# A change to a kernel

A Trainium2 kernel in Tile for eight cores. Each change is traced through the code before it is run; then its result is given, and at the end why.

## The reference

~~~python
import numpy as np
import jax
import jax.numpy as jnp
def _softmax(x, axis=-1):
    return jax.nn.softmax(x, axis=axis)
def _gelu(x):
    return jax.nn.gelu(x, approximate=True)
def _silu(x):
    return jax.nn.silu(x)
def _sigmoid(x):
    return jax.nn.sigmoid(x)
def _layernorm(x, axis=-1, eps=1e-05):
    m = jnp.mean(x, axis=axis, keepdims=True)
    v = jnp.var(x, axis=axis, keepdims=True)
    return (x - m) / jnp.sqrt(v + eps)
def _scatter_add(tgt, idx, src, axis=0):
    return tgt.at[idx].add(src)
def _segment_sum(src, seg, n):
    return jax.ops.segment_sum(src, seg, n)
kernel_name = 'mk_seq_preln_d1_jaxref_r8_290538'
def setup_float32(seed: int=0):
    np.random.seed(seed)
    _w = jnp.asarray
    def _L0_attn_setup():
        import jax, jax.numpy as jnp
        import numpy as np
        NUM_HEADS = 16
        EPS = 1e-06
        def _split_heads(t, h):
            b, s, d = t.shape
            return t.reshape(b, s, h, d // h).transpose(0, 2, 1, 3)
        key = jax.random.key(0)
        ks = jax.random.split(key, 6)
        b, s, d = (4, 512, 128)
        scale = 1.0 / np.sqrt(d)
        return {'x': jax.random.normal(ks[0], (b, s, d), dtype=jnp.float32), 'wq': jax.random.normal(ks[1], (d, d), dtype=jnp.float32) * scale, 'wk': jax.random.normal(ks[2], (d, d), dtype=jnp.float32) * scale, 'wv': jax.random.normal(ks[3], (d, d), dtype=jnp.float32) * scale, 'wo': jax.random.normal(ks[4], (d, d), dtype=jnp.float32) * scale, 'bo': jnp.zeros((d,), dtype=jnp.float32)}
    _L0_attn_in = _L0_attn_setup()
    def _L0_ffn_setup():
        import jax, jax.numpy as jnp
        import numpy as np
        S, B, H, F, E, K = (256, 2, 128, 256, 8, 2)
        def _moe_forward(hidden_states, router_w, w1, b1, w2, b2):
            s, b, h = hidden_states.shape
            T = s * b
            x = hidden_states.reshape(T, h)
            logits = jnp.einsum('th,eh->te', x, router_w)
            topk_logits, topk_idx = jax.lax.top_k(logits, K)
            probs = jax.nn.softmax(topk_logits, axis=-1)
            combine = jnp.zeros((T, E), dtype=x.dtype)
            combine = combine.at[jnp.arange(T)[:, None], topk_idx].add(probs.astype(x.dtype))
            hmid = jnp.einsum('th,efh->etf', x, w1) + b1[:, None, :]
            hmid = jax.nn.gelu(hmid, approximate=False)
            y = jnp.einsum('etf,ehf->eth', hmid, w2) + b2[:, None, :]
            out = jnp.einsum('eth,te->th', y, combine)
            return out.reshape(s, b, h)
        key = jax.random.key(0)
        ks = jax.random.split(key, 6)
        std = 0.02
        return {'hidden_states': jax.random.normal(ks[0], (S, B, H), dtype=jnp.float32), 'router_w': jax.random.normal(ks[1], (E, H), dtype=jnp.float32) * std, 'w1': jax.random.normal(ks[2], (E, F, H), dtype=jnp.float32) * (1.0 / np.sqrt(H)), 'b1': jnp.zeros((E, F), dtype=jnp.float32), 'w2': jax.random.normal(ks[3], (E, H, F), dtype=jnp.float32) * (1.0 / np.sqrt(F)), 'b2': jnp.zeros((E, H), dtype=jnp.float32)}
    _L0_ffn_in = _L0_ffn_setup()
    _d = {'L0_attn_x': _L0_attn_in['x'], 'L0_attn_wq': _L0_attn_in['wq'], 'L0_attn_wk': _L0_attn_in['wk'], 'L0_attn_wv': _L0_attn_in['wv'], 'L0_attn_wo': _L0_attn_in['wo'], 'L0_attn_bo': _L0_attn_in['bo'], 'L0_ffn_router_w': _L0_ffn_in['router_w'], 'L0_ffn_w1': _L0_ffn_in['w1'], 'L0_ffn_b1': _L0_ffn_in['b1'], 'L0_ffn_w2': _L0_ffn_in['w2'], 'L0_ffn_b2': _L0_ffn_in['b2']}
    _x0 = _d['L0_attn_x']
    _d['L0_attn_x'] = jax.random.normal(jax.random.fold_in(jax.random.key(0), 1), (4, 1024, 128), dtype=_x0.dtype)
    del _x0
    return _d
def reference_float32(L0_attn_x, L0_attn_wq, L0_attn_wk, L0_attn_wv, L0_attn_wo, L0_attn_bo, L0_ffn_router_w, L0_ffn_w1, L0_ffn_b1, L0_ffn_w2, L0_ffn_b2):
    def _L0_attn_ref(x, wq, wk, wv, wo, bo):
        import jax, jax.numpy as jnp
        import numpy as np
        NUM_HEADS = 16
        EPS = 1e-06
        def _split_heads(t, h):
            b, s, d = t.shape
            return t.reshape(b, s, h, d // h).transpose(0, 2, 1, 3)
        h = NUM_HEADS
        q = _split_heads(x @ wq.T, h)
        k = _split_heads(x @ wk.T, h)
        v = _split_heads(x @ wv.T, h)
        qf = jax.nn.elu(q) + 1.0
        kf = jax.nn.elu(k) + 1.0
        k_sum = jnp.sum(kf, axis=-2)
        denom = jnp.sum(qf * k_sum[:, :, None, :], axis=-1, keepdims=True) + EPS
        kv = jnp.einsum('bhsd,bhse->bhde', kf, v)
        q_kv = jnp.einsum('bhsd,bhde->bhse', qf, kv)
        out = q_kv / denom
        b, _, s, dh = out.shape
        out = out.transpose(0, 2, 1, 3).reshape(b, s, h * dh)
        return out @ wo.T + bo
    def _L0_ffn_ref(hidden_states, router_w, w1, b1, w2, b2):
        import jax, jax.numpy as jnp
        import numpy as np
        S, B, H, F, E, K = (256, 2, 128, 256, 8, 2)
        def _moe_forward(hidden_states, router_w, w1, b1, w2, b2):
            s, b, h = hidden_states.shape
            T = s * b
            x = hidden_states.reshape(T, h)
            logits = jnp.einsum('th,eh->te', x, router_w)
            topk_logits, topk_idx = jax.lax.top_k(logits, K)
            probs = jax.nn.softmax(topk_logits, axis=-1)
            combine = jnp.zeros((T, E), dtype=x.dtype)
            combine = combine.at[jnp.arange(T)[:, None], topk_idx].add(probs.astype(x.dtype))
            hmid = jnp.einsum('th,efh->etf', x, w1) + b1[:, None, :]
            hmid = jax.nn.gelu(hmid, approximate=False)
            y = jnp.einsum('etf,ehf->eth', hmid, w2) + b2[:, None, :]
            out = jnp.einsum('eth,te->th', y, combine)
            return out.reshape(s, b, h)
        return _moe_forward(hidden_states, router_w, w1, b1, w2, b2)
    x = L0_attn_x
    x = x + _L0_attn_ref(_layernorm(x, axis=-1), L0_attn_wq, L0_attn_wk, L0_attn_wv, L0_attn_wo, L0_attn_bo)
    x = x + _L0_ffn_ref(_layernorm(x, axis=-1), L0_ffn_router_w, L0_ffn_w1, L0_ffn_b1, L0_ffn_w2, L0_ffn_b2)
    return x
_drawn_inputs = setup_float32
def setup_float32(seed=0):
    import zlib
    import numpy as np
    out = dict(_drawn_inputs(seed))
    spreads = {'L0_attn_bo': (0.0, 0.1), 'L0_ffn_b1': (0.0, 0.1), 'L0_ffn_b2': (0.0, 0.1)}
    factors = {}
    for name, (base, spread) in spreads.items():
        noise = np.random.default_rng([zlib.crc32(name.encode()), seed]).standard_normal(out[name].shape)
        drawn = base * np.exp(spread * noise) if base else spread * noise
        out[name] = jnp.asarray(drawn.astype(out[name].dtype))
    for name, factor in factors.items():
        out[name] = (out[name] * factor).astype(out[name].dtype)
    return out
def setup_inputs():
    return {k: jnp.asarray(v).astype(jnp.bfloat16) for k, v in setup_float32(0).items()}
def reference(**inputs):
    out = reference_float32(**{k: v.astype(jnp.float32) for k, v in inputs.items()})
    return jax.tree.map(lambda v: v.astype(jnp.bfloat16), out)
~~~

## The kernel

This version passes the check below.

~~~python
from concourse import mybir, bass
from concourse.replica_groups import get_cc_xor_peer_info
BF = mybir.dt.bfloat16
F32 = mybir.dt.float32
ACT = mybir.ActivationFunctionType
ALU = mybir.AluOpType
ENG = mybir.EngineType
def input_shard_spec():
    return {"L0_attn_x": (("core_a", "core_b"), None, None)}
def kernel(tc, ins, outs):
    nc = tc.nc
    out = outs[0]
    x = ins["L0_attn_x"]
    mult, add, sub, vmax, vmin = ALU.mult, ALU.add, ALU.subtract, ALU.max, ALU.min
    peh = nc.tensor.partition_id() % 2
    dvh = nc.vector.partition_id() % 2
    poh = nc.gpsimd.partition_id() % 2
    with (
        tc.sbuf_pool(name="const", bufs=1) as cp,
        tc.sbuf_pool(name="work", bufs=1) as wp,
        tc.sbuf_pool(name="gel", bufs=5) as gp,
        tc.psum_pool(name="psm", bufs=1) as pm,
    ):
        ov = out.rearrange("b s h -> (b s) h").rearrange("(b p a c) h -> p a b c h", b=4, a=2, c=4)
        every = wp.tile([128, 2, 4, 4, 128], BF, name="every")
        ob = wp.tile([128, 4, 128], BF, name="ob")
        w1T = wp.tile([128, 16, 128], BF, name="w1T")
        w2T = wp.tile([128, 16, 128], BF, name="w2T")
        xm = wp.tile([128, 512], BF, name="xm")
        cB = wp.tile([128, 512], BF, name="cB")
        at = wp.tile([128, 512], BF, name="at")
        wT = wp.tile([128, 3, 128], BF, name="wT")
        cx = wp.tile([128, 32, 16], BF, name="cx")
        rdyn = wp.tile([128, 2], BF, name="rdyn")
        rdyn2 = wp.tile([128, 2], BF, name="rdyn2")
        order_region = tc.manual_schedule(engines={ENG.PE, ENG.DVE, ENG.Activation, ENG.Pool})
        order_region.__enter__()
        with tc.psum_pool(name="psa", bufs=1) as pa:
            xq = [wp.tile([128, 4, 128], BF, name=f"xq{k}") for k in (0, 1)]
            xv = x[0, :, :].rearrange("(p c) h -> p c h", c=8)
            wn = wp.tile([128, 4, 128], BF, name="wn")
            for k in (0, 1):
                nc.sync.dma_start(out=xq[k][:], in_=xv[:, 4 * k:4 * k + 4, :])
            nc.sync.dma_start(out=wn[:, 0, :], in_=ins["L0_attn_wk"][:, :])
            nc.scalar.add_instruction(mybir.InstLoadActFuncSet(
                name=nc.get_next_instruction_name(), act_func_set_id=6,
                engine=ENG.Activation, ins=[], outs=[]))
            for i, n in ((1, "wq"), (2, "wv"), (3, "wo")):
                nc.sync.dma_start(out=wn[:, i, :], in_=ins["L0_attn_" + n][:, :])
            w1n = wp.tile([128, 16, 128], BF, name="w1n")
            nc.sync.dma_start(out=w1n[:], in_=ins["L0_ffn_w1"][:, :, :].rearrange("e (q c) h -> (e q) c h", c=16))
            b1 = wp.tile([128, 16], BF, name="b1")
            nc.sync.dma_start(out=b1[:], in_=ins["L0_ffn_b1"][:, :].rearrange("e (q c) -> (e q) c", c=16))
            bo_col = wp.tile([128, 1], BF, name="bo_col")
            nc.sync.dma_start(out=bo_col[:], in_=ins["L0_attn_bo"][:].rearrange("(p o) -> p o", o=1))
            w2n = wp.tile([128, 8, 256], BF, name="w2n")
            rwn = wp.tile([128, 128], BF, name="rwn")
            nc.vector.memset(rwn[:], 0.0)
            nc.sync.dma_start(out=rwn[0:8, :], in_=ins["L0_ffn_router_w"][:, :])
            b2n = wp.tile([128, 128], BF, name="b2n")
            nc.vector.memset(b2n[:], 0.0)
            nc.sync.dma_start(out=b2n[0:8, :], in_=ins["L0_ffn_b2"][:, :])
            nc.sync.dma_start(out=w2n[:], in_=ins["L0_ffn_w2"][:, :, :].rearrange("e h f -> h e f"))
            bo_b = wp.tile([128, 128], BF, name="bo_b")
            nc.sync.dma_start(out=bo_b[:], in_=ins["L0_attn_bo"][:].rearrange("(o p) -> o p", o=1).to_broadcast([128, 128]))
            ones = cp.tile([128, 256], BF, name="ones")
            nc.vector.memset(ones[:], 1.0)
            mean = cp.tile([128, 1], BF, name="mean")
            nc.vector.memset(mean[:], 1.0 / 128)
            eps5 = cp.tile([128, 1], F32, name="eps5")
            nc.vector.memset(eps5[:], 1e-5)
            eps6 = cp.tile([128, 1], F32, name="eps6")
            nc.vector.memset(eps6[:], 1e-6)
            onesz = cp.tile([128, 128], BF, name="onesz")
            nc.vector.memset(onesz[:], 1.0)
            nc.vector.memset(onesz[:, 0:1], 0.0)
            ksb = wp.tile([128, 128], BF, name="ksb")
            e0 = cp.tile([128, 128], BF, name="e0")
            r0 = wp.tile([128, 128], BF, name="r0")
            nc.vector.memset(r0[:, 0:1], 0.0)
            def diagm(name, off, dia, n=128, eng=None):
                t = cp.tile([n, n], BF, name=name)
                (eng or nc.gpsimd).memset(t[:], off)
                def fin():
                    nc.gpsimd.affine_select(out=t[:], in_=t[:], compare_op=ALU.not_equal, fill=dia,
                                            base=0, pattern=[[-1, n]], channel_multiplier=1)
                return t, fin
            def band(t, n, width, chan):
                nc.gpsimd.affine_select(out=t[:], in_=t[:], compare_op=ALU.is_ge, fill=0.0,
                                        base=0, pattern=[[1, n]], channel_multiplier=-chan)
                nc.gpsimd.affine_select(out=t[:], in_=t[:], compare_op=ALU.is_ge, fill=0.0,
                                        base=width - 1, pattern=[[-1, n]], channel_multiplier=chan)
            ident, f_ident = diagm("ident", 0.0, 1.0)
            f_ident()
            cen, f_cen = diagm("cen", -1.0 / 128, 127.0 / 128, eng=nc.vector)
            nident, f_nident = diagm("nident", 0.0, -1.0, eng=nc.vector)
            m16 = cp.tile([128, 16], BF, name="m16")
            nc.vector.memset(m16[:], 1.0)
            nc.vector.memset(rdyn[:, bass.ds(dvh, 1)], 0.0)
            selE = cp.tile([128, 128], BF, name="selE")
            f_cen()
            f_nident()
            nc.gpsimd.memset(rdyn2[:, bass.ds(poh, 1)], 0.0)
            nc.gpsimd.affine_select(out=m16[:], in_=m16[:], compare_op=ALU.is_ge, fill=0.0,
                                    base=0, pattern=[[-8, 16]], channel_multiplier=1)
            nc.gpsimd.affine_select(out=m16[:], in_=m16[:], compare_op=ALU.is_ge, fill=0.0,
                                    base=7, pattern=[[8, 16]], channel_multiplier=-1)
            mask = cp.tile([128, 16, 8], BF, name="mask")
            nc.gpsimd.tensor_copy(out=mask[:], in_=m16[:].unsqueeze(2).to_broadcast([128, 16, 8]))
            maskf = mask[:].rearrange("p a b -> p (a b)")
            nc.gpsimd.memset(selE[:], 1.0 / 16)
            band(selE, 128, 16, 16)
            wu = pm.tile([128, 256], F32, name="wu", tag="o1")
            def warm(n):
                for _ in range(n):
                    nc.tensor.matmul(wu[:], ones[:, 0:128], ones[:], start=True, stop=True)
            nc.tensor.matmul(wu[:, 0:128], ones[:, 0:128], ones[:, bass.ds(peh * 128, 128)], start=True, stop=True)
            warm(2)
            def nudge():
                nc.tensor.matmul(wu[:, 0:64], ones[:, 0:128], ones[:, 0:64], start=True, stop=True)
            st = wp.tile([128, 8, 6], F32, name="st")
            mv = wp.tile([128, 8, 2], F32, name="mv")
            lv = wp.tile([128, 8], F32, name="lv")
            rs = wp.tile([128, 8], F32, name="rs")
            def loc(h, t):
                g = h if t < 4 else 1 - h
                return xq[(t % 4) // 2][:, bass.ds(g + t % 2 * 2, 1), :].rearrange("p a b -> p (a b)")
            def stats(g):
                def ag(j):
                    nc.vector.bn_aggr(out=mv[:, j, :], in_=st[:, j, :])
                for i in range(4):
                    j = 4 * g + i
                    nc.vector.bn_stats(out=st[:, j, :], in_=loc(dvh, j))
                    if i:
                        ag(j - 1)
                ag(4 * g + 3)
            def rstd(g):
                s = slice(4 * g, 4 * g + 4)
                nc.scalar.activation(out=lv[:, s], in_=mv[:, s, 1], func=ACT.Ln, bias=eps5[:], scale=1.0)
                nc.scalar.activation(out=rs[:, s], in_=lv[:, s], func=ACT.Exp, scale=-0.5)
            xT = wp.tile([128, 2, 512], BF, name="xT")
            xTps = []
            def xtrans(g, tiles):
                if len(xTps) == g:
                    xTps.append(pa.tile([128, 512], BF, name="xTp", tag=f"c{g}"))
                for i in tiles:
                    nc.tensor.transpose(xTps[g][:, i * 128:(i + 1) * 128], loc(peh, 4 * g + i), ident[:])
            krs = []
            def kraw(g):
                kp = pa.tile([128, 4, 128], F32, name="kp", tag=f"c{2 + g}")
                for i in range(4):
                    nc.tensor.matmul(kp[:, i, :], xT[:, g, i * 128:(i + 1) * 128], wT[:, 0, :], start=True, stop=True)
                krs.append(kp)
            xs = wp.tile([128, 8, 128], BF, name="xs")
            w10 = wp.tile([128, 16], BF, name="w10")
            def xscale(g):
                h2 = poh if g == 0 else 1 - poh
                for k in (0, 1):
                    s2 = slice(4 * g + 2 * k, 4 * g + 2 * k + 2)
                    nc.gpsimd.tensor_tensor(out=xs[:, s2, :], in0=xq[k][:].rearrange("p (j g) h -> p j g h", g=2)[:, :, bass.ds(h2, 1), :].rearrange("p j g h -> p j (g h)"),
                                            in1=rs[:, s2].unsqueeze(2).to_broadcast([128, 2, 128]), op=mult)
            ks = wp.tile([128, 2, 512], BF, name="ks")
            ke = wp.tile([128, 2, 512], BF, name="ke")
            kA = wp.tile([128, 8, 128], BF, name="kA")
            kB = wp.tile([128, 8, 128], BF, name="kB")
            def kscale(g):
                nc.vector.tensor_tensor(out=ks[:, g, :].rearrange("p (a b) -> p a b", a=4), in0=krs[g][:],
                                        in1=rs[:, 4 * g:4 * g + 4].unsqueeze(2).to_broadcast([128, 4, 128]), op=mult)
            def kexp(g):
                nc.scalar.activation(out=ke[:, g, :], in_=ks[:, g, :], func=ACT.Exp)
            def flat(t, g):
                return t[:, 4 * g:4 * g + 4, :].rearrange("p a b -> p (a b)")
            def krelu(g):
                nc.vector.tensor_scalar(out=flat(kB, g), in0=ks[:, g, :], scalar1=0.0, scalar2=None, op0=vmax)
            def kmin(g):
                nc.vector.tensor_scalar(out=flat(kA, g), in0=ke[:, g, :], scalar1=1.0, scalar2=None, op0=vmin)
            def gmm(g, src, first=False, last=False):
                for j in range(4 * g, 4 * g + 4):
                    f, l = first and j % 4 == 0, last and j % 4 == 3
                    nc.tensor.matmul(ksm, src[:, j, :], ones[:, 0:1], start=f, stop=l, skip_group_check=True)
                    nc.tensor.matmul(gT, xs[:, j, :], src[:, j, :], start=False, stop=l, skip_group_check=True)
            w1p = {}
            def w1trans(g, tag, tiles=range(4)):
                if g not in w1p:
                    w1p[g] = pm.tile([128, 4, 128], F32, name="w1p", tag=tag)
                t = w1p[g]
                for i in tiles:
                    c = 4 * g + i
                    nc.tensor.matmul(t[:, i, :], w1n[:, c, :], ident[:], start=True, stop=False)
                    nc.tensor.matmul(t[:, i, :], w10[:, c:c + 1].to_broadcast([128, 128]), nident[:], start=False, stop=True)
            def w1evac(g):
                nc.scalar.copy(out=w1T[:, 4 * g:4 * g + 4, :], in_=w1p[g][:])
            def w2trans(g, pool, tag, tiles=range(8), t=None):
                if t is None:
                    t = pool.tile([128, 8, 128], BF, name="w2p", tag=tag)
                for i in tiles:
                    nc.tensor.transpose(t[:, i, :], w2n[:, :, 8 * g + i::16], ident[:])
                return t
            def w2evac(g, t, lo_=0, hi_=8):
                nc.vector.tensor_copy(out=w2T[:, 8 * g + lo_:8 * g + hi_, :], in_=t[:, lo_:hi_, :])
            wTp = pm.tile([128, 4, 128], BF, name="wTp", tag="o0")
            wTr = wp.tile([128, 4, 128], BF, name="wTr")
            stats(0)
            stats(1)
            xtrans(0, (0, 1))
            warm(1)
            nc.tensor.transpose(wTp[:, 0, :], wn[:, 0, :], ident[:])
            nc.scalar.copy(out=wTr[:, 0, :], in_=wTp[:, 0, :])
            xtrans(0, (2, 3))
            warm(1)
            nc.scalar.copy(out=xT[:, 0, :], in_=xTps[0][:])
            wkc = pm.tile([128, 128], F32, name="wkc", tag="m0")
            nc.tensor.matmul(wkc[:], cen[:], wTr[:, 0, :], start=True, stop=True)
            nc.scalar.copy(out=wT[:, 0, :], in_=wkc[:])
            rstd(0)
            xscale(0)
            xtrans(1, range(4))
            nc.scalar.copy(out=xT[:, 1, :], in_=xTps[1][:])
            nudge()
            kraw(0)
            for i in (1, 2, 3):
                nc.tensor.transpose(wTp[:, i, :], wn[:, i, :], ident[:])
            rstd(1)
            nc.scalar.copy(out=wTr[:, 1:4, :], in_=wTp[:, 1:4, :])
            nc.gpsimd.tensor_copy(out=w10[:], in_=w1n[:, :, 0])
            nc.gpsimd.tensor_tensor(out=w1n[:, :, 0], in0=b1[:], in1=w10[:], op=add)
            xscale(1)
            nc.gpsimd.memset(e0[:], 0.0)
            nc.gpsimd.memset(e0[:, 0:1], 1.0 / 128)
            hident, f_hident = diagm("hident", 0.0, 0.5)
            f_hident()
            xb = wp.tile([128, 4, 128], F32, name="xb")
            for k in (0, 1):
                nc.gpsimd.tensor_tensor(out=xb[:, 2 * k:2 * k + 2, :], in0=xq[k][:].rearrange("p (j g) h -> p j g h", g=2)[:, :, bass.ds(poh, 1), :].rearrange("p j g h -> p j (g h)"),
                                        in1=bo_b[:].unsqueeze(1).to_broadcast([128, 2, 128]), op=add)
            kscale(0)
            warm(1)
            kraw(1)
            kexp(0)
            krelu(0)
            x2s = []
            def x2pre(a):
                s = slice(a * 256, (a + 1) * 256)
                x2 = pa.tile([128, 256], F32, name="x2", tag=f"c{a}")
                nc.tensor.matmul(x2[:], cen[:], xT[:, 0, s], start=True, stop=False)
                x2s.append(x2)
            def x2bo(a):
                nc.tensor.matmul(x2s[a][:], cen[:], bo_col[:].to_broadcast([128, 256]), start=False, stop=False)
            x2pre(0)
            x2pre(1)
            xsTp = pa.tile([128, 512], BF, name="xsTp", tag="c2")
            for j in range(4):
                nc.tensor.transpose(xsTp[:, j * 128:(j + 1) * 128], xs[:, j, :], ident[:])
            rwT = wp.tile([128, 8], BF, name="rwT")
            rwc = wp.tile([128, 2, 8], BF, name="rwc")
            rwm = wp.tile([128, 2, 8], BF, name="rwm")
            wocT = wp.tile([128, 128], BF, name="wocT")
            b2e = wp.tile([128, 128], BF, name="b2e")
            misc = pm.tile([128, 312], F32, name="misc", tag="o0")
            lg = misc[:, 280:312].rearrange("p (a b) -> p a b", a=4)
            wqc = pm.tile([128, 2, 128], F32, name="wqc", tag="m1")
            nc.tensor.matmul(misc[:, 256:264], rwn[:], ident[:, 0:8], start=True, stop=True)
            nc.tensor.matmul(wqc[:].rearrange("p a b -> p (a b)"), cen[:],
                             wTr[:, 1:3, :].rearrange("p a b -> p (a b)"), start=True, stop=True)
            nc.scalar.copy(out=rwT[:], in_=misc[:, 256:264])
            nc.scalar.copy(out=wT[:, 1:3, :], in_=wqc[:])
            gtk = pm.tile([128, 129], F32, name="gT", tag="m0")
            gT, ksm = gtk[:, 0:128], gtk[:, 128:129]
            kscale(1)
            gmm(0, kB, first=True)
            kexp(1)
            xsT = wp.tile([128, 512], BF, name="xsT")
            nc.vector.tensor_copy(out=xsT[:], in_=xsTp[:])
            nc.tensor.matmul(misc[:, 264:272], cen[:], rwT[:], start=True, stop=True)
            w1trans(0, "o1")
            nc.scalar.copy(out=rwc[:, 0, :], in_=misc[:, 264:272])
            krelu(1)
            kmin(0)
            qps = []
            for a in (0, 1):
                qp = pa.tile([128, 256], F32, name="qp", tag=f"c{3 - a}")
                nc.tensor.matmul(qp[:], wT[:, 1, :], xsT[:, a * 256:(a + 1) * 256], start=True, stop=True)
                qps.append(qp)
            qe = wp.tile([128, 512], BF, name="qe")
            qm = wp.tile([128, 512], BF, name="qm")
            qf = wp.tile([128, 512], BF, name="qf")
            for a in (0, 1):
                s = slice(a * 256, (a + 1) * 256)
                nc.scalar.activation(out=qe[:, s], in_=qps[a][:], func=ACT.Exp)
            def qmin(a):
                s = slice(a * 256, (a + 1) * 256)
                nc.vector.tensor_scalar(out=qm[:, s], in0=qe[:, s], scalar1=1.0, scalar2=None, op0=vmin)
            def qsum(a):
                s = slice(a * 256, (a + 1) * 256)
                nc.vector.scalar_tensor_tensor(out=qf[:, s], in0=qps[a][:], scalar=0.0, in1=qm[:, s], op0=vmax, op1=add)
            gmm(1, kB)
            gmm(0, kA)
            w1evac(0)
            kmin(1)
            nc.vector.tensor_tensor(out=rwc[:, 1, :], in0=misc[:, 264:272], in1=rwc[:, 0, :], op=sub)
            gmm(1, kA, last=True)
            for i in (0, 1):
                nc.tensor.matmul(misc[:, 272:280], wn[:, 3, :], rwc[:, i, :], start=(i == 0), stop=(i == 1))
            nc.tensor.matmul(misc[:, 0:128], wn[:, 3, :], cen[:], start=True, stop=True)
            nc.tensor.matmul(misc[:, 128:256], selE[:], b2n[:], start=True, stop=True)
            x2bo(0)
            x2bo(1)
            gTs = wp.tile([128, 128], BF, name="gTs")
            qmin(0)
            qsum(0)
            qmin(1)
            nc.vector.tensor_tensor(out=ksb[:], in0=maskf, in1=ksm.to_broadcast([128, 128]), op=mult)
            nc.scalar.copy(out=gTs[:], in_=gT)
            qsum(1)
            dens = []
            def denom(a):
                den = pa.tile([128, 256], F32, name="den", tag=f"c{3 - a}")
                nc.tensor.matmul(den[:], ksb[:], qf[:, a * 256:(a + 1) * 256], start=True, stop=True)
                dens.append(den)
            denom(0)
            for i in (0, 1):
                nc.tensor.matmul(lg, bo_col[:].to_broadcast([128, 128]), rwc[:, i, :].unsqueeze(1).to_broadcast([128, 4, 8]),
                                 start=(i == 0), stop=False, skip_group_check=True)
                for j in range(4):
                    nc.tensor.matmul(lg[:, j, :], xT[:, 0, j * 128:(j + 1) * 128], rwc[:, i, :], start=False, stop=False,
                                     skip_group_check=True)
            kvp = pm.tile([128, 128], F32, name="kvp", tag="m1")
            nc.tensor.matmul(kvp[:], gTs[:], wT[:, 2, :], start=True, stop=True)
            denom(1)
            w1trans(1, "o1", range(3))
            kvb = wp.tile([128, 128], BF, name="kvb")
            nc.vector.tensor_tensor(out=kvb[:], in0=kvp[:], in1=maskf, op=mult)
            nc.vector.tensor_copy(out=b2e[:], in_=misc[:, 128:256])
            lnd = wp.tile([128, 512], F32, name="lnd")
            rden = wp.tile([128, 512], F32, name="rden")
            for a in (0, 1):
                nc.scalar.activation(out=lnd[:, a * 256:(a + 1) * 256], in_=dens[a][:], func=ACT.Ln, bias=eps6[:], scale=1.0)
            for a in (0, 1):
                s = slice(a * 256, (a + 1) * 256)
                nc.scalar.activation(out=rden[:, s], in_=lnd[:, s], func=ACT.Exp, scale=-1.0)
            num = pm.tile([128, 512], F32, name="num", tag="m0")
            for a in (0, 1):
                s = slice(a * 256, (a + 1) * 256)
                nc.tensor.matmul(num[:, s], kvb[:], qf[:, s], start=True, stop=True)
            w1trans(1, "o1", (3,))
            nc.scalar.copy(out=wocT[:], in_=misc[:, 0:128])
            nc.scalar.copy(out=rwm[:, 0, :], in_=misc[:, 272:280])
            w1evac(1)
            w2a = w2trans(0, pa, "c3")
            w1trans(2, "m1", (0, 1))
            for a in (0, 1):
                s = slice(a * 256, (a + 1) * 256)
                nc.vector.tensor_tensor(out=at[:, s], in0=num[:, s], in1=rden[:, s], op=mult)
            nc.vector.tensor_tensor(out=rwm[:, 1, :], in0=misc[:, 272:280], in1=rwm[:, 0, :], op=sub)
            w2evac(0, w2a)
            sq = wp.tile([128, 512], BF, name="sq")
            hi = wp.tile([128, 512], BF, name="hi")
            for a in (0, 1):
                s = slice(a * 256, (a + 1) * 256)
                nc.tensor.matmul(x2s[a][:], wocT[:], at[:, s], start=False, stop=True)
                nc.scalar.activation(out=sq[:, s], in_=x2s[a][:], func=ACT.Square)
                if a == 0:
                    w1trans(2, "m1", (2,))
            for a in (0, 1):
                for j in (2 * a, 2 * a + 1):
                    for i in (0, 1):
                        nc.tensor.matmul(lg[:, j, :], at[:, j * 128:(j + 1) * 128], rwm[:, i, :], start=False,
                                         stop=(i == 1), skip_group_check=True)
            mx = wp.tile([128, 4, 8], F32, name="mx")
            for j in range(4):
                nc.vector.max(out=mx[:, j, :], in_=lg[:, j, :])
            def hi_copy(a):
                s = slice(a * 256, (a + 1) * 256)
                nc.vector.tensor_copy(out=hi[:, s], in_=x2s[a][:])
                if a == 0:
                    nc.gpsimd.memset(hi[0:1, s], 1.0)
            hi_copy(0)
            w1trans(2, "m1", (3,))
            ops = {}
            def opinit(qs, tag):
                n = 128 * len(qs)
                op = pm.tile([128, n], F32, name="op", tag=tag)
                for i, q in enumerate(qs):
                    ops[q] = op[:, i * 128:(i + 1) * 128]
                    nc.tensor.matmul(ops[q], at[:, q * 128:(q + 1) * 128], wTr[:, 3, :], start=(i == 0), stop=False, skip_group_check=True)
                return op
            w1evac(2)
            lv2 = wp.tile([128, 4], F32, name="lv2")
            r2 = wp.tile([128, 4], F32, name="r2")
            w1trans(3, "o1", (0, 1))
            vr = pm.tile([128, 4], F32, name="vr", tag="m0")
            for j in range(4):
                nc.tensor.matmul(vr[:, j:j + 1], sq[:, j * 128:(j + 1) * 128], mean[:], start=True, stop=True)
            w1trans(3, "o1", (2, 3))
            nc.scalar.activation(out=lv2[:], in_=vr[:], func=ACT.Ln, bias=eps5[:], scale=1.0)
            nc.scalar.activation(out=r0[:, 1:128], in_=lv2[:, 0:1].to_broadcast([128, 127]), func=ACT.Exp, scale=-0.5)
            nc.scalar.activation(out=r2[:], in_=lv2[:], func=ACT.Exp, scale=-0.5)
            nc.scalar.add_instruction(mybir.InstLoadActFuncSet(
                name=nc.get_next_instruction_name(), act_func_set_id=10,
                engine=ENG.Activation, ins=[], outs=[]))
            dg = wp.tile([128, 4, 128], BF, name="dg")
            ls = wp.tile([128, 4, 8], F32, name="ls")
            ms = wp.tile([128, 4], F32, name="ms")
            gsel = wp.tile([128, 4, 8], F32, name="gsel")
            lz = wp.tile([128, 4, 8], F32, name="lz")
            th = wp.tile([128, 4, 8], F32, name="th")
            def router_th():
                nc.vector.tensor_tensor(out=lz[:], in0=ls[:], in1=r2[:].unsqueeze(2).to_broadcast([128, 4, 8]), op=mult)
                nc.scalar.activation(out=th[:], in_=lz[:], func=ACT.Tanh, scale=0.5)
            def router_tail(j0, n=1):
                js = slice(j0, j0 + n)
                nc.vector.scalar_tensor_tensor(
                    out=cx[:, 8 * j0:8 * (j0 + n), :],
                    in0=th[:, js, :].rearrange("p a b -> p (a b)").unsqueeze(2).to_broadcast([128, 8 * n, 16]),
                    scalar=1.0,
                    in1=gsel[:, js, :].rearrange("p a b -> p (a b)").unsqueeze(2).to_broadcast([128, 8 * n, 16]),
                    op0=add, op1=mult)
            def router_cb(j0, n=1):
                cBp = pm.tile([128, 128 * n], F32, name="cBp", tag="m1")
                for i in range(n):
                    j = j0 + i
                    nc.tensor.matmul(cBp[:, i * 128:(i + 1) * 128],
                                     cx[:, 8 * j:8 * j + 8, :].rearrange("p a b -> p (a b)"), hident[:],
                                     start=True, stop=True)
                return cBp
            def router_ev(j0, cBp, n=1):
                nc.vector.tensor_copy(out=cB[:, j0 * 128:(j0 + n) * 128], in_=cBp[:])
            def dgm(j, eng=nc.vector):
                eng.tensor_scalar(out=dg[:, j, :], in0=ident[:], scalar1=r2[:, j:j + 1], scalar2=None, op0=mult)
            def rbe(rb, n):
                nc.tensor.matmul(rb[:, 0:n], e0[:], ones[:, 0:n], start=True, stop=False, skip_group_check=True)
            def rbm(rb, js, lt=onesz[:], first=False):
                for i, j in enumerate(js):
                    nc.tensor.matmul(rb[:, i * 128:(i + 1) * 128], lt, dg[:, j, :], start=(i == 0 and first),
                                     stop=(i == len(js) - 1), skip_group_check=True)
            def xmm(rb, js):
                n = 128 * len(js)
                s = slice(128 * js[0], 128 * js[0] + n)
                nc.vector.tensor_tensor(out=xm[:, s], in0=rb[:, 0:n], in1=hi[:, s], op=mult)
            nc.vector.tensor_tensor(out=ms[:], in0=mx[:, :, 0], in1=mx[:, :, 1], op=add)
            nc.vector.tensor_tensor(out=gsel[:], in0=lg, in1=mx[:, :, 1:2].to_broadcast([128, 4, 8]), op=ALU.is_ge)
            nc.vector.scalar_tensor_tensor(out=ls[:], in0=lg, scalar=2.0,
                                           in1=ms[:].unsqueeze(2).to_broadcast([128, 4, 8]), op0=mult, op1=sub)
            rb0 = pa.tile([128, 256], F32, name="rb0", tag="c2")
            rb1 = pm.tile([128, 128], F32, name="rb1", tag="m1")
            rbe(rb0, 128)
            rbe(rb1, 128)
            w2b = w2trans(1, pm, "o0", (0, 1))
            nc.tensor.matmul(rb0[:, 0:128], r0[:], ident[:], start=False, stop=True, skip_group_check=True)
            w2trans(1, pm, "o0", (2, 3), w2b)
            opinit((0,), "m0")
            dgm(1)
            rbm(rb1, (1,))
            w2trans(1, pm, "o0", range(4, 8), w2b)
            router_th()
            xmm(rb0, (0,))
            xmm(rb1, (1,))
            hi_copy(1)
            nc.vector.tensor_copy(out=w1T[:, 12:14, :], in_=w1p[3][:, 0:2, :])
        order = [(0, 0), (1, 0), (0, 1), (1, 1), (2, 0), (2, 1), (3, 0), (3, 1)]
        hps, ges, gss = {}, {}, {}
        def fill(i, hp, p=(0, 8)):
            qd, hh = order[i]
            hps[i, p] = hp
            for c in range(*p):
                nc.tensor.matmul(hp[:, c - p[0], :], w1T[:, 8 * hh + c, :], xm[:, qd * 128:(qd + 1) * 128], start=True, stop=True)
        def gelu(i, p=(0, 8)):
            if p[0] == 0:
                ges[i] = gp.tile([128, 8, 128], BF, name="ge_")
            nc.scalar.activation(out=ges[i][:, p[0]:p[1], :], in_=hps[i, p][:], func=ACT.Gelu)
        def opb2(qs):
            for q in qs:
                nc.tensor.matmul(ops[q], cB[:, q * 128:(q + 1) * 128], b2e[:], start=False, stop=False, skip_group_check=True)
        def scale(i, p, eng):
            qd = order[i][0]
            if p[0] == 0:
                gss[i] = gp.tile([128, 8, 128], BF, name="gs")
            n = p[1] - p[0]
            eng.tensor_tensor(out=gss[i][:, p[0]:p[1], :], in0=ges[i][:, p[0]:p[1], :],
                              in1=cB[:, qd * 128:(qd + 1) * 128].unsqueeze(1).to_broadcast([128, n, 128]), op=mult)
        def scales(i):
            scale(i, (0, 6), nc.vector)
            scale(i, (6, 8), nc.gpsimd)
        def down(i, p=(0, 8)):
            qd, hh = order[i]
            for c in range(*p):
                nc.tensor.matmul(ops[qd], gss[i][:, c, :], w2T[:, 8 * hh + c, :], start=False,
                                 stop=(hh == 1 and c == 7), skip_group_check=True)
        def fillh(pool, i, k):
            fill(i, pool.tile([128, 4, 128], F32, name="hp", tag=f"h{(0, 3, 2, 1)[(2 * i + k) % 4]}"), (4 * k, 4 * k + 4))
        def geluh(i, k):
            gelu(i, (4 * k, 4 * k + 4))
        def half(pool, i, k):
            fillh(pool, i, k)
            geluh(i, k)
        def whole(pool, i):
            half(pool, i, 0)
            half(pool, i, 1)
        with tc.psum_pool(name="psh", bufs=1, reuse_waits="tile") as ph:
            for k in range(4):
                ph.tile([128, 4, 128], F32, name="hp", tag=f"h{k}")
            whole(ph, 0)
            router_tail(0)
            router_tail(1)
            nc.vector.tensor_copy(out=w1T[:, 14:16, :], in_=w1p[3][:, 2:4, :])
            whole(ph, 1)
            dgm(2, nc.gpsimd)
            dgm(3, nc.gpsimd)
            cBp = router_cb(0)
            router_ev(0, cBp)
            whole(ph, 2)
            scales(0)
            cBp = router_cb(1)
            router_ev(1, cBp)
            half(ph, 3, 0)
            down(0)
            rb2 = pm.tile([128, 256], F32, name="rb2", tag="m1")
            rbm(rb2, (2, 3), ones[:, 0:128], True)
            half(ph, 3, 1)
            scales(1)
            xmm(rb2, (2, 3))
            nc.gpsimd.memset(xm[0:1, 256:512], 1.0)
            router_tail(2, 2)
            opinit((1,), "o1")
            down(1)
            opb2((0, 1))
            whole(ph, 4)
            cBp = router_cb(2, 2)
            scales(2)
            w2evac(1, w2b)
            router_ev(2, cBp, 2)
            whole(ph, 5)
            opinit((3,), "o0")
            opinit((2,), "m1")
            down(2)
            scales(3)
            whole(ph, 6)
            scale(4, (0, 8), nc.vector)
            nc.vector.tensor_tensor(out=ob[:, 0, :], in0=ops[0], in1=xb[:, 0, :], op=add)
            down(3)
            whole(ph, 7)
            scale(5, (0, 8), nc.vector)
            nc.vector.tensor_tensor(out=ob[:, 1, :], in0=ops[1], in1=xb[:, 1, :], op=add)
            opb2((2, 3))
            down(4)
            scale(6, (0, 8), nc.vector)
            down(5)
            down(6)
            scale(7, (0, 4), nc.vector)
            scale(7, (4, 6), nc.vector)
            scale(7, (6, 8), nc.vector)
            nc.vector.tensor_tensor(out=ob[:, 2, :], in0=ops[2], in1=xb[:, 2, :], op=add)
            down(7)
            nc.vector.tensor_tensor(out=ob[:, 3, :], in0=ops[3], in1=xb[:, 3, :], op=add)
        order_region.__exit__(None, None, None)
        with tc.collective(replica_groups=[list(range(8))], shared_outs=[every[:]], sems=7) as cc:
            for arm in tc.SwitchCoreId([ENG.Pool, ENG.SP], n=128):
                r = arm.logical % 8
                base = arm.logical - r
                def nsem(ranks):
                    return sum(bin(get_cc_xor_peer_info(base + k, k).peer_dma_mask).count("1") for k in ranks)
                if r == 0:
                    cc.wait_entry_barrier(synchronizes=[every[:]])
                    def store(dst, src):
                        nc.sync.dma_start(out=dst, in_=src)
                    def recv(sem, n, r0, r1, dst):
                        cc.wait_inc(cc.sems[sem], n * nsem(range(r0, r1)), acquire=[dst])
                    def rows(t, a, b0, b1, c0, c1):
                        return t[:, a, b0:b1, c0:c1, :].rearrange("p b c h -> p b (c h)")
                    def others(a, b0, b1, c0, c1):
                        store(rows(ov, a, b0, b1, c0, c1), rows(every, a, b0, b1, c0, c1))
                    with tc.manual_schedule(engines={ENG.SP, ENG.Pool}):
                        store(ov[:, 0, 0, 0:4:2, :], ob[:, 0:2, :])
                        recv(5, 1, 1, 8, every[:, 0, :, 0:2, :])
                        others(0, 1, 4, 0, 2)
                        recv(0, 1, 1, 8, every[:, 0, :, 2:4, :])
                        others(0, 1, 4, 2, 4)
                        store(ov[:, 0, 0, 1:4:2, :], every[:, 0, 0, 1:4:2, :])
                        store(ov[:, 1, 0, 0, :], ob[:, 2, :])
                        nc.gpsimd.dma_start(out=ov[:, 1, 0, 2, :], in_=ob[:, 3, :])
                        recv(2, 1, 1, 2, every[:, 1, 0, 1, :])
                        store(ov[:, 1, 0, 1, :], every[:, 1, 0, 1, :])
                        recv(1, 1, 2, 8, every[:, 1, 1:4, 0:2, :])
                        others(1, 1, 4, 0, 2)
                        recv(6, 1, 1, 2, every[:, 1, 0, 3, :])
                        nc.gpsimd.dma_start(out=ov[:, 1, 0, 3, :], in_=every[:, 1, 0, 3, :])
                        recv(3, 1, 2, 6, every[:, 1, 1:3, 2:4, :])
                        others(1, 1, 3, 2, 4)
                        recv(4, 1, 6, 8, every[:, 1, 3:4, 2:4, :])
                        others(1, 3, 4, 2, 4)
                else:
                    info = get_cc_xor_peer_info(arm.logical, r)
                    for q, sem in enumerate((5, 0, 2 if r == 1 else 1, 6 if r == 1 else 3 if r < 6 else 4)):
                        cc.remote_dma(every[:, q // 2, r // 2, q % 2 * 2 + r % 2, :], ob[:, q, :], remote_sem=cc.sems[sem], pid=info.peer_pid,
                                      routing_id=info.peer_routing_id, dma_engine_mask=info.peer_dma_mask)
~~~

## The check

Each version is built for the chip and then run in the instruction-level simulator with its race detector on. The run must end, and the outputs must be finite and agree with the reference within bounds. A version can fail by a data race, a semaphore race, a deadlock, NaN or inf, wrong values, a read of memory that it has not written, or a refusal by the build. The simulator fills memory that was never written with NaN and refuses most reads of bytes that still belong to an earlier tile. Tile gives a tile its slot at its first write; tiles of one tag take their slots in the order in which the code first writes them, while other ready work may be reordered; a deadlock over slots is found when the kernel is built.

## Change 1, to the kernel above

~~~diff
--- before.py
+++ after.py
@@ -415,14 +415,12 @@
                     scalar=1.0,
                     in1=gsel[:, js, :].rearrange("p a b -> p (a b)").unsqueeze(2).to_broadcast([128, 8 * n, 16]),
                     op0=add, op1=mult)
-            def router_cb(j0, n=1):
-                cBp = pm.tile([128, 128 * n], F32, name="cBp", tag="m1")
+            def router_cb(j0, cBp, n=1):
                 for i in range(n):
                     j = j0 + i
                     nc.tensor.matmul(cBp[:, i * 128:(i + 1) * 128],
                                      cx[:, 8 * j:8 * j + 8, :].rearrange("p a b -> p (a b)"), hident[:],
                                      start=True, stop=True)
-                return cBp
             def router_ev(j0, cBp, n=1):
                 nc.vector.tensor_copy(out=cB[:, j0 * 128:(j0 + n) * 128], in_=cBp[:])
             def dgm(j, eng=nc.vector):
@@ -450,13 +448,14 @@
             w2trans(1, pm, "o0", (2, 3), w2b)
             opinit((0,), "m0")
             dgm(1)
+            dgm(2, nc.gpsimd)
+            dgm(3, nc.gpsimd)
             rbm(rb1, (1,))
             w2trans(1, pm, "o0", range(4, 8), w2b)
             router_th()
             xmm(rb0, (0,))
             xmm(rb1, (1,))
-            hi_copy(1)
-            nc.vector.tensor_copy(out=w1T[:, 12:14, :], in_=w1p[3][:, 0:2, :])
+            nc.vector.tensor_copy(out=w1T[:, 12:16, :], in_=w1p[3][:])
         order = [(0, 0), (1, 0), (0, 1), (1, 1), (2, 0), (2, 1), (3, 0), (3, 1)]
         hps, ges, gss = {}, {}, {}
         def fill(i, hp, p=(0, 8)):
@@ -502,41 +501,48 @@
             whole(ph, 0)
             router_tail(0)
             router_tail(1)
-            nc.vector.tensor_copy(out=w1T[:, 14:16, :], in_=w1p[3][:, 2:4, :])
+            hi_copy(1)
             whole(ph, 1)
-            dgm(2, nc.gpsimd)
-            dgm(3, nc.gpsimd)
-            cBp = router_cb(0)
-            router_ev(0, cBp)
-            whole(ph, 2)
+            mb = pm.tile([128, 256], F32, name="mb", tag="m1")
+            nb = pm.tile([128, 256], F32, name="nb", tag="o1")
+            rbe(mb, 128)
+            rbm(mb, (2,))
+            router_cb(0, mb[:, 128:256])
+            router_ev(0, mb[:, 128:256])
+            xmm(mb, (2,))
+            fillh(ph, 2, 0)
+            router_cb(1, nb[:, 128:256])
+            rbe(nb, 128)
+            rbm(nb, (3,))
+            geluh(2, 0)
+            half(ph, 2, 1)
             scales(0)
-            cBp = router_cb(1)
-            router_ev(1, cBp)
+            opb2((0,))
+            router_ev(1, nb[:, 128:256])
             half(ph, 3, 0)
             down(0)
-            rb2 = pm.tile([128, 256], F32, name="rb2", tag="m1")
-            rbm(rb2, (2, 3), ones[:, 0:128], True)
             half(ph, 3, 1)
             scales(1)
-            xmm(rb2, (2, 3))
-            nc.gpsimd.memset(xm[0:1, 256:512], 1.0)
+            xmm(nb, (3,))
             router_tail(2, 2)
             opinit((1,), "o1")
             down(1)
-            opb2((0, 1))
+            opb2((1,))
             whole(ph, 4)
-            cBp = router_cb(2, 2)
+            cB2 = pm.tile([128, 256], F32, name="cB2", tag="m1")
+            router_cb(2, cB2, 2)
             scales(2)
             w2evac(1, w2b)
-            router_ev(2, cBp, 2)
-            whole(ph, 5)
+            half(ph, 5, 0)
+            half(ph, 5, 1)
             opinit((3,), "o0")
-            opinit((2,), "m1")
             down(2)
             scales(3)
+            router_ev(2, cB2, 2)
             whole(ph, 6)
             scale(4, (0, 8), nc.vector)
             nc.vector.tensor_tensor(out=ob[:, 0, :], in0=ops[0], in1=xb[:, 0, :], op=add)
+            opinit((2,), "m1")
             down(3)
             whole(ph, 7)
             scale(5, (0, 8), nc.vector)
~~~

### Trace

1. The diff, hunk by hunk.
- `router_cb` takes its PSUM target as an argument and no longer allocates a tile of tag `m1`.
- `dgm(2, nc.gpsimd)` and `dgm(3, nc.gpsimd)` move up, before `rbm(rb1, (1,))`. They write `dg[:, 2:4, :]`.
- `hi_copy(1)` leaves the `psa` block and now stands after `router_tail(1)` inside `psh`. The two `w1T` copies (12:14 and 14:16) merge into one.
- `rb2` and its `rbm` with `ones` go. `mb` (tag `m1`) and `nb` (tag `o1`), each [128, 256] F32, come in. Columns 0:128 take the scale broadcast and 128:256 the router output.
- `nc.gpsimd.memset(xm[0:1, 256:512], 1.0)` goes. `xmm` is split into `(2,)` and `(3,)`.
- `opb2((0, 1))` is split and its first half moves up. `cB2` (tag `m1`) replaces the returned tile. `router_ev(2, ...)` and `opinit((2,), "m1")` move later.

2. `router_cb` and its operands. `router_cb(0, mb[:, 128:256])` gives i = 0, j = 0 and writes `cBp[:, 0:128]`, which is mb columns 128:256. `router_cb(1, nb[:, 128:256])` does the same with j = 1. `router_cb(2, cB2, 2)` writes columns 0:128 for j = 2 and 128:256 for j = 3. Widths match in `router_ev`: 128, 128 and 256. Every tile is 1 KiB per partition, inside one 2 KiB bank. This closes.

3. Do the start flags in a shared bank destroy a sum? In `mb`, `rbe` starts columns 0:128 and `rbm(mb, (2,))` adds with start=False. Only then does `router_cb(0, ...)` start columns 128:256. The Trainium skill's PSUM page says a starting matmul clears bits over the whole bank but not the data, so the finished sum stays. In `nb`, `router_cb(1, ...)` starts and ends first, then `rbe` starts, then `rbm(nb, (3,))` adds onto columns 0:128 whose bits `rbe` set. No open group is interrupted, so both sums come out right.

4. Is `dg` ready? `dgm` reads `ident` and `r2`, both SBUF, which Pool may read. `r2` is written by the third `nc.scalar.activation` after `vr`, before these lines. Pool's preceding work is the `hi[0:1, 0:256]` memset, which waits only on `hi_copy(0)`. No cycle, and `dg[:, 2, :]` and `dg[:, 3, :]` exist before `rbm`.

5. Does the late `hi_copy(1)` read overwritten bytes? It reads `x2s[1]`, a tile of `psa` tag `c1`, after the `psa` block has ended. The `psh` tiles are made in the order h0..h3. Fills take tags by `(0, 3, 2, 1)[(2 * i + k) % 4]`: i = 0 takes h0 and h3; i = 1 takes h2 and h1. If h1 lies on c1's bank, its first write is the second half of `whole(ph, 1)`, after `hi_copy(1)` in program order, and `reuse_waits="tile"` ties that write to the old tile. `hi_copy(1)` itself waits on the `x2s[1]` matmul and on earlier DVE work, the router tails. Those need `th` and `gsel`, produced before any fill, so even a wait by all of `psh` on `hi_copy(1)` would form no cycle. Whether the builder accepts a read of a tile after its pool's block is not printed; this stays an unknown rather than a finding.

6. The merged copy `w1T[:, 12:16, :]` reads all of `w1p[3]`, whose matmuls for i = 0..3 were issued before `vr` and after it. The first user of chunks 8..15 is fill 2, order (0, 1). This copy also frees `o1` before `nb` is first written. Closed.

7. Slots. Tag `m1` runs rb1, mb, cB2, op(2). rb1 is freed by `xmm(rb1, (1,))`; mb by `router_ev(0, ...)` and `xmm(mb, (2,))`; cB2 by `router_ev(2, cB2, 2)`. Tag `o1` runs w1p[3], nb, op(1). nb is freed by `xmm(nb, (3,))`, which DVE reaches after `scales(1)`; that waits on `geluh(3, ...)` nowhere, only on gelu 1 and `cB` quarter 1. `opinit((1,), "o1")` on PE waits for it, and nothing DVE runs before it needs op(1). `opinit((2,), "m1")` waits on `router_ev(2, ...)`, which follows `scales(3)`; gelu 3 needs only fill 3. The op(3) write on `o0` waits on `w2evac(1, w2b)`, which follows `scales(2)` and needs only earlier PE work. No wait points backward.

8. The final sums. `opb2((0,))` runs after `opinit((0,), "m0")` and `router_ev(0, ...)`, and before `down(0)`. `opb2((1,))` follows `opinit((1,), "o1")` and `router_ev(1, ...)`. `opb2((2, 3))` follows both late opinits and `router_ev(2, ...)`. `down(4)`, the first to add to ops[2], comes after `opinit((2,), "m1")`. Order is kept.

9. What was the removed memset for? `w1n[:, :, 0]` is overwritten with b1 + w10, and `w1trans` subtracts w10 from every row. So row 0 of `w1T` holds b1, and row 0 of `xm` must be 1.0 for the bias to be added. Who now makes row 0 of `xm[:, 256:512]` equal 1?

10. The first half, by hand: `e0[:, 0:1]` is 1/128, so `rbe` gives 128 * 1/128 = 1 in row 0 and 0 elsewhere. `onesz` has column 0 zero, so `rbm` adds nothing to row 0. Row 0 of rb1 is 1. `hi_copy(0)` sets `hi[0:1, 0:256]` to 1.0. The product is 1 * 1 = 1, as wanted (rb0 likewise, through `r0[:, 0:1]` = 0).

11. The second half: mb and nb also have 1 in row 0. But the memset in `hi_copy` stands under `if a == 0:`, and the diff does not touch that line. For a = 1 only `tensor_copy(out=hi[:, 256:512], in_=x2s[1][:])` runs. Row 0 of `hi[:, 256:512]` is therefore feature 0 of the centered residual, one value per token.

12. `xmm(mb, (2,))` gives `xm[0, 256:384]` = 1 * hi[0, 256:384], and `xmm(nb, (3,))` does the same for 384:512. No other line writes row 0 of those columns. Fills 4 to 7 (quarters 2 and 3) then compute b1 times the centered feature 0 in place of b1 times 1. Before the change the row was forced to 1.0 after `xmm(rb2, (2, 3))`.

13. Size. `spreads` draws `L0_ffn_b1` as 0.1 times noise, so it is not zero. Feature 0 is of order 1 with either sign. The pre-activation error is about 0.1 * |h0 - 1|, some 0.14 rms, on values of order 1. Through GELU, the down product over 256 terms and two gates, that leaves roughly 0.05 to 0.1 on an output of order 1.5, larger for tokens whose h0 is strongly negative. Half of every core's tokens are affected. The values are finite, and every byte read was written.

14. Forecast. The certain fault on every schedule is the bias row of quarters 2 and 3: the memset that forced it is gone, while `if a == 0:` still limits the one on `hi`. The read of `x2s[1]` past its pool's block is the second risk; it would show earlier, at the build or as a refused read, but the printed lines order it before the h1 write. Nothing found hangs. The version should run to its end and give wrong finite values, unless the bounds are loose enough to admit the error.

Verdict before the run: it gives wrong values (chance of passing: 7 in 100).

### Result

The version gave wrong values.

~~~text
AssertionError: relative error 4.283884e-02 > 2e-2
assert 0.04283883567432323 < 0.02
~~~

## Trying a fix

Steps 11 and 12 found it: the message's 4.283884e-02, above the bound 2e-2, is the output error from `b1` multiplied by feature 0 in quarters 2 and 3. Row 0 of `hi[:, 256:512]` must be 1.0, so `hi_copy` needs its memset for a = 1 too.

~~~diff
--- before.py
+++ after.py
@@ -373,6 +373,5 @@
                 s = slice(a * 256, (a + 1) * 256)
                 nc.vector.tensor_copy(out=hi[:, s], in_=x2s[a][:])
-                if a == 0:
-                    nc.gpsimd.memset(hi[0:1, s], 1.0)
+                nc.gpsimd.memset(hi[0:1, s], 1.0)
             hi_copy(0)
             w1trans(2, "m1", (3,))
~~~

With the memset unconditional, row 0 of `mb` and `nb` is 1 and row 0 of `hi` is 1.0, so both `xmm` calls write 1. The new Pool memset waits only for the `hi_copy(1)` copy, which needs nothing later from Pool, and both `xmm` reads follow it. No tile or space is added. The run had already reached the comparison, so a second numerical fault hidden by the first is the main remaining risk. Chance of passing: 93 in 100.

The patched version passed the check.

The pass confirms the cause: one memset made unconditional brings the output within bounds. It cures the fault and keeps every line of the change, giving up only one small Pool write. The forecast's "waits only for the `hi_copy(1)` copy" is not exact: Pool's queue also holds it behind `dgm(2, nc.gpsimd)` and `dgm(3, nc.gpsimd)`. The late `x2s[1]` read stays as it was; the patched version was not run on a chip.

## Why change 1 failed

The rule is in the code: `b1` reaches the pre-activation only through row 0 of `w1T`, so row 0 of `xm` has to be 1; with no later write to that row, the product in `xmm` must supply it. Before the change `nc.gpsimd.memset(xm[0:1, 256:512], 1.0)` forced it for quarters 2 and 3, although `hi_copy` already skipped a = 1. A chip executing these instructions would add the same wrong bias.

The trace in hindsight. Steps 9 to 12 decided it, by the true cause. Step 8 is false in "`down(4)`, the first to add to ops[2]": `opb2((2, 3))` stands before `down(4)` and adds first, onto what `opinit((2,), "m1")` started. The order it closes still holds.

Step 13's estimate holds up: 0.1 × √2 is 0.14, and 0.05 to 0.1 over 1.5 on half the tokens is about 2.4% to 4.7% overall if the relative error is a ratio of norms, which the message does not say; the measured error lies in that range.

Step 5 rested on unprinted bank placement and builder behaviour. The failing run reached the comparison, so neither the build nor the simulator refused the late `x2s[1]` read. The patched version keeps that read where the change put it and passed, so the values it reads did not spoil the output. No deadlock was reported in either run, as step 7 expected.

To carry over. When a change deletes a write that forces a constant row, compute that row through the replacing product, with every factor as it is written, including under a condition such as `if a == 0:`, and check that the product is the constant for every column range.
